# Rescheduling the shared PSUM bank's users within each step of a pipelined cross-attention block written in raw Bass

A Trainium2 kernel in raw Bass, reviewed for correctness before it was run.

## The reference

~~~python
import numpy as np
import jax
import jax.numpy as jnp
def _softmax(x, axis=-1):
    return jax.nn.softmax(x, axis=axis)
def _gelu(x):
    return jax.nn.gelu(x, approximate=True)
def _silu(x):
    return jax.nn.silu(x)
def _sigmoid(x):
    return jax.nn.sigmoid(x)
def _layernorm(x, axis=-1, eps=1e-05):
    m = jnp.mean(x, axis=axis, keepdims=True)
    v = jnp.var(x, axis=axis, keepdims=True)
    return (x - m) / jnp.sqrt(v + eps)
def _scatter_add(tgt, idx, src, axis=0):
    return tgt.at[idx].add(src)
def _segment_sum(src, seg, n):
    return jax.ops.segment_sum(src, seg, n)
kernel_name = 'mk_xattn_seq_d1_seqx_r8_93e95c'
def setup_inputs(seed: int=0):
    np.random.seed(seed)
    _w = jnp.asarray
    def _rec_inputs():
        import jax
        import jax.numpy as jnp
        _rk = jax.random.key(seed)
        x = -0.0002928 + 1 * jax.random.normal(jax.random.fold_in(_rk, 1), (16, 256, 128), jnp.float32)
        _lenS = 256 - jax.random.randint(jax.random.fold_in(_rk, 7), (16,), 0, max(1, 256 // 4) + 1, jnp.int32)
        _lenS2 = 64 - jax.random.randint(jax.random.fold_in(_rk, 8), (16,), 0, max(1, 64 // 4) + 1, jnp.int32)
        _ctx_1024P = jax.random.normal(jax.random.fold_in(_rk, 11), (16, 16, 128), jnp.float32)
        _ctx_1024c = jax.random.dirichlet(jax.random.fold_in(_rk, 511), 0.3 * jnp.ones((16,), jnp.float32), (16, 64))
        _ctx_1024t = jnp.einsum('bsk,bkd->bsd', _ctx_1024c, _ctx_1024P)
        _ctx_1024t = _ctx_1024t * jax.lax.rsqrt(jnp.mean(jnp.square(_ctx_1024t)) + 1e-12) * 0.953939
        ctx_1024 = -1.39393e-06 + 0.999914 * (_ctx_1024t + 0.3 * jax.random.normal(jax.random.fold_in(_rk, 611), (16, 64, 128), jnp.float32))
        _validS = jnp.arange(256)[None, :] < _lenS[:, None]
        _validS2 = jnp.arange(64)[None, :] < _lenS2[:, None]
        _causal = jnp.tril(jnp.ones((256, 256), dtype=bool))
        mask_BxSxS2_bk0 = jnp.logical_not(jnp.broadcast_to(_validS2[:, None, :], (16, 256, 64)))
        return (x, ctx_1024, mask_BxSxS2_bk0)
    x, ctx_1024, mask_BxSxS2_bk0 = _rec_inputs()
    def _L0_xattn_setup():
        import jax, jax.numpy as jnp
        import numpy as np
        EPS = 1e-05
        def layer_norm(x, w, b):
            mu = jnp.mean(x, axis=-1, keepdims=True)
            var = jnp.var(x, axis=-1, keepdims=True)
            return (x - mu) * jax.lax.rsqrt(var + EPS) * w + b
        key = jax.random.key(seed)
        ks = jax.random.split(key, 12)
        B, N, M, C = (2, 256, 256, 128)
        H = 16
        hid = 4 * C
        s = lambda d: 1.0 / np.sqrt(d)
        return {'x': jax.random.normal(ks[0], (B, N, C), jnp.float32), 'context': jax.random.normal(ks[1], (B, M, C), jnp.float32), 'xa_mask': jax.random.bernoulli(ks[2], 0.1, (B, N, M)), 'qn_w': jnp.ones((C,), jnp.float32), 'qn_b': jnp.zeros((C,), jnp.float32), 'cn_w': jnp.ones((C,), jnp.float32), 'cn_b': jnp.zeros((C,), jnp.float32), 'n2_w': jnp.ones((C,), jnp.float32), 'n2_b': jnp.zeros((C,), jnp.float32), 'q_w': jax.random.normal(ks[3], (C, C), jnp.float32) * s(C), 'kv_w': jax.random.normal(ks[4], (C, 2 * C), jnp.float32) * s(C), 'proj_w': jax.random.normal(ks[5], (C, C), jnp.float32) * s(C), 'proj_b': jnp.zeros((C,), jnp.float32), 'fc1_w': jax.random.normal(ks[6], (C, hid), jnp.float32) * s(C), 'fc1_b': jnp.zeros((hid,), jnp.float32), 'fc2_w': jax.random.normal(ks[7], (hid, C), jnp.float32) * s(hid), 'fc2_b': jnp.zeros((C,), jnp.float32)}
    _L0_xattn_all = _L0_xattn_setup()
    _L0_xattn_in = {k: v for k, v in _L0_xattn_all.items() if k in ('qn_w', 'qn_b', 'cn_w', 'cn_b', 'n2_w', 'n2_b', 'q_w', 'kv_w', 'proj_w', 'proj_b', 'fc1_w', 'fc1_b', 'fc2_w', 'fc2_b')}
    del _L0_xattn_all
    return {'x': x, 'ctx_1024': ctx_1024, 'mask_BxSxS2_bk0': mask_BxSxS2_bk0, 'L0_xattn_qn_w': _L0_xattn_in['qn_w'], 'L0_xattn_qn_b': _L0_xattn_in['qn_b'], 'L0_xattn_cn_w': _L0_xattn_in['cn_w'], 'L0_xattn_cn_b': _L0_xattn_in['cn_b'], 'L0_xattn_n2_w': _L0_xattn_in['n2_w'], 'L0_xattn_n2_b': _L0_xattn_in['n2_b'], 'L0_xattn_q_w': _L0_xattn_in['q_w'], 'L0_xattn_kv_w': _L0_xattn_in['kv_w'], 'L0_xattn_proj_w': _L0_xattn_in['proj_w'], 'L0_xattn_proj_b': _L0_xattn_in['proj_b'], 'L0_xattn_fc1_w': _L0_xattn_in['fc1_w'], 'L0_xattn_fc1_b': _L0_xattn_in['fc1_b'], 'L0_xattn_fc2_w': _L0_xattn_in['fc2_w'], 'L0_xattn_fc2_b': _L0_xattn_in['fc2_b']}
def reference(x, ctx_1024, mask_BxSxS2_bk0, L0_xattn_qn_w, L0_xattn_qn_b, L0_xattn_cn_w, L0_xattn_cn_b, L0_xattn_n2_w, L0_xattn_n2_b, L0_xattn_q_w, L0_xattn_kv_w, L0_xattn_proj_w, L0_xattn_proj_b, L0_xattn_fc1_w, L0_xattn_fc1_b, L0_xattn_fc2_w, L0_xattn_fc2_b):
    import jax
    import jax.numpy as jnp
    def _L0_xattn_ref(x, context, xa_mask, qn_w, qn_b, cn_w, cn_b, n2_w, n2_b, q_w, kv_w, proj_w, proj_b, fc1_w, fc1_b, fc2_w, fc2_b):
        import jax, jax.numpy as jnp
        import numpy as np
        EPS = 1e-05
        def layer_norm(x, w, b):
            mu = jnp.mean(x, axis=-1, keepdims=True)
            var = jnp.var(x, axis=-1, keepdims=True)
            return (x - mu) * jax.lax.rsqrt(var + EPS) * w + b
        B, N, C = x.shape
        M = context.shape[1]
        H = 16
        D = C // H
        scale = D ** (-0.5)
        xq = layer_norm(x, qn_w, qn_b)
        ctx = layer_norm(context, cn_w, cn_b)
        q = (xq @ q_w).reshape(B, N, H, D)
        kv = (ctx @ kv_w).reshape(B, M, 2, H, D)
        k, v = (kv[:, :, 0], kv[:, :, 1])
        attn = jnp.einsum('bnhd,bmhd->bhnm', q, k) * scale
        neg = -jnp.finfo(attn.dtype).max
        attn = jnp.where(xa_mask[:, None, :, :], neg, attn)
        attn = jax.nn.softmax(attn, axis=-1)
        out = jnp.einsum('bhnm,bmhd->bnhd', attn, v).reshape(B, N, C)
        out = out @ proj_w + proj_b
        x = x + out
        h = layer_norm(x, n2_w, n2_b)
        h = jax.nn.gelu(h @ fc1_w + fc1_b, approximate=False) @ fc2_w + fc2_b
        return x + h
    x = _L0_xattn_ref(x, ctx_1024, mask_BxSxS2_bk0, L0_xattn_qn_w, L0_xattn_qn_b, L0_xattn_cn_w, L0_xattn_cn_b, L0_xattn_n2_w, L0_xattn_n2_b, L0_xattn_q_w, L0_xattn_kv_w, L0_xattn_proj_w, L0_xattn_proj_b, L0_xattn_fc1_w, L0_xattn_fc1_b, L0_xattn_fc2_w, L0_xattn_fc2_b)
    return x
_drawn_inputs = setup_inputs
def setup_inputs(seed=0):
    import zlib
    import numpy as np
    out = dict(_drawn_inputs(seed))
    spreads = {'L0_xattn_qn_w': (1.0, 0.2),
     'L0_xattn_qn_b': (0.0, 0.407),
     'L0_xattn_cn_w': (1.0, 0.2),
     'L0_xattn_cn_b': (0.0, 0.1),
     'L0_xattn_n2_w': (1.0, 0.2),
     'L0_xattn_n2_b': (0.0, 0.1),
     'L0_xattn_proj_b': (0.0, 0.1),
     'L0_xattn_fc1_b': (0.0, 0.1),
     'L0_xattn_fc2_b': (0.0, 0.1)}
    factors = {}
    for name, (base, spread) in spreads.items():
        noise = np.random.default_rng([zlib.crc32(name.encode()), seed]).standard_normal(out[name].shape)
        drawn = base * np.exp(spread * noise) if base else spread * noise
        out[name] = jnp.asarray(drawn.astype(out[name].dtype))
    for name, factor in factors.items():
        out[name] = (out[name] * factor).astype(out[name].dtype)
    return out
~~~

## The kernel before

This version failed with a data race:

~~~text
PsumBankConflict: PSUM bank conflict (core 0): Activation READ(bank7) and the earlier PE WRITE(bank7) both use PSUM bank 7, partitions 0-31, and nothing orders them: the earlier instruction is PE instruction #56 and engine Activation is only synchronized with PE instructions through #54. Two engines may not access one 2048-byte PSUM bank within the same 32-partition quadrant at the same time, reads included and whether or not their bytes overlap (here partitions 0-127 on PE and 0-95 on Activation): the bank is one single-ported RAM per partition and the hardware does not arbitrate. On trn2 the NEFF runs to completion and NRT reports TRAINIUM_NC_ERROR_TYPE_PSUM_COLLISION (NRT_EXEC_COMPLETED_WITH_ERR, code 1004), a colliding read can return corrupted data and a colliding Activation or DVE write is mostly dropped; measured for every pairing of a PE write, an Activation read or write and a DVE read or write in one block, clean across quadrants and across banks. Order the two with a semaphore wait, or put them on different banks. (neuron-cc's scheduler fences such pairs, in a pass concourse does not run; Tile serializes the accesses to each PSUM bank.)
Prior Instruction I-1446 :  PE Matmult out=[dt.float32@bank7_set+128:[[512, 128], [1, 128]]] in=[dt.float32@ident_set:[[128, 128], [1, 128]], dt.float32@xn0_set+128:[[256, 128], [1, 128]]] start_tensor_calc=True stop_tensor_calc=True is_transpose=True tile_size=(128, 128) tile_position=(0, 0)  update:S[xt_tr]++1
[cut]
~~~

~~~python
from contextlib import ExitStack
import numpy as np
import concourse.bass as bass
from concourse import mybir
F32 = mybir.dt.float32
F32R = mybir.dt.float32r
BF16 = mybir.dt.bfloat16
ALU = mybir.AluOpType
ACT = mybir.ActivationFunctionType
AX = mybir.AxisListType
P = 128
B, N, M, C = 16, 256, 64, 128
H = 16
D = C // H
HID = 4 * C
EPS = 1e-5
SCALE = float(D) ** -0.5
BIG = float(2.0 ** 96)
G = 4
HG = H // G
R = HG * D
TB = N // P
NT = B * TB
NC = B * M // P
NPAIR = H // 2
MC = M + 2 * H
KH = HID // P
CH = 4
NCH = NT // CH
WQ, WK, WV, WP, W1, W2 = 0, C, 2 * C, 3 * C, 4 * C, 4 * C + HID
WCOLS = W2 + HID
def ds(start, size):
    return bass.ds(start, size)
def xattn_block(nc, x, ctx_in, mask, weights, vecs, rows, ident_in, identb_in, hsel_in, vsel_in,
                rsel_in, out):
    stack = ExitStack()
    with stack:
        def sb(name, shape, dt):
            return stack.enter_context(nc.sbuf_tensor(name, shape, dt))
        def sem(name):
            return stack.enter_context(nc.semaphore(name))
        bank = [stack.enter_context(nc.psum_tensor(f"bank{n}", [P, 512], F32)) for n in range(8)]
        w = sb("w", [P, WCOLS], F32)
        vec = sb("vec", [P, 6 + KH], F32)
        row = sb("row", [P, 2, C], F32)
        ident = sb("ident", [P, P], F32)
        identb = sb("identb", [P, P], BF16)
        hsel = sb("hsel", [P, HG], F32)
        vsel = sb("vsel", [P, 2, R], F32)
        rsel = sb("rsel", [MC, NPAIR, P], BF16)
        xs = sb("xs", [P, NT, C], F32)
        x1 = sb("x1", [P, NT, C], F32)
        wq = sb("wq", [P, C], F32)
        wk = sb("wk", [P, C], F32)
        wv = sb("wv", [P, C], F32)
        w1 = sb("w1", [P, HID], F32)
        w1hl = sb("w1hl", [P, 2, HID], F32R)
        b1 = sb("b1", [P, KH], F32)
        pb = sb("pb", [P, C], F32)
        fold = sb("fold", [P, 2, P], F32)
        fcol = sb("fcol", [P, 3], F32)
        ones = sb("ones", [P, P], F32)
        cs = sb("cs", [P, NC, C], F32)
        cn = sb("cn", [P, NC, C], F32)
        ct = sb("ct", [P, B, 2, M], F32)
        khl = sb("khl", [P, 2, B * M], F32R)
        ks = sb("ks", [P, G, B * M], F32R)
        vraw = sb("vraw", [P, B, C], F32)
        mkw = sb("mkw", [P, NT, M // 4], mybir.dt.int32)
        mk = mkw[:, :, :].bitcast(mybir.dt.uint8)
        maskbig = sb("maskbig", [P, NT, M], BF16)
        effm = sb("effm", [P, NT, M], BF16)
        allm = sb("allm", [P, NT], F32)
        NS = NC + NT
        stats = sb("stats", [P, NS, 6], F32)
        sa = sb("sa", [P, NS], F32)
        sd = sb("sd", [P, NS], F32)
        sq = sb("sq", [P, NS], F32)
        mean = sb("mean", [P, NS], F32)
        var = sb("var", [P, NS], F32)
        std = sb("std", [P, NS], F32)
        rstd = sb("rstd", [P, NS], F32)
        shift = sb("shift", [P, NS], F32)
        ln_done, nr_done, dr_done = sem("ln_done"), sem("nr_done"), sem("dr_done")
        stats2 = sb("stats2", [P, NT, 6], F32)
        xn = [sb(f"xn{p}", [P, TB, C], F32) for p in range(2)]
        xt = sb("xt", [P, N], F32)
        qhl = [sb(f"qhl{p}", [P, 2, N], F32R) for p in range(2)]
        qs = [sb(f"qs{p}", [P, G, N], F32R) for p in range(2)]
        kbd = [sb(f"kbd{p}", [P, G, HG, M], F32R) for p in range(2)]
        vbd = [sb(f"vbd{p}", [P, G, 2, R], F32) for p in range(2)]
        mc = [sb(f"mc{p}", [P, TB, MC], BF16) for p in range(2)]
        cmax = sb("cmax", [P, TB, H], F32)
        mct = [sb(f"mct{p}", [MC, N], BF16) for p in range(2)]
        pt = [sb(f"pt{p}", [P, NPAIR, N], F32) for p in range(2)]
        lnd = sb("lnd", [P, N], F32)
        rden = sb("rden", [P, N], F32)
        nr = sb("nr", [P, N], F32)
        dr = sb("dr", [P, N], F32)
        on = [sb(f"on{p}", [P, N], F32) for p in range(2)]
        h2 = [sb(f"h2{p}", [P, CH, C], F32) for p in range(2)]
        hhl = [sb(f"hhl{p}", [P, 2, CH * P], F32R) for p in range(2)]
        gl = [sb(f"gl{p}", [P, KH, CH * P], F32) for p in range(2)]
        x1b = [sb(f"x1b{p}", [P, CH, C], F32) for p in range(2)]
        yo = [sb(f"yo{p}", [P, CH, C], F32) for p in range(2)]
        s_bank = bank[0:4]
        t_bank = bank[4:6]
        od = bank[6]
        misc = bank[7]
        ld_w, ld_v, ld_c, ld_m = sem("ld_w"), sem("ld_v"), sem("ld_c"), sem("ld_m")
        ld_x = [sem(f"ld_x{n}") for n in range(4)]
        dve = sem("dve_chain")
        wfold_in, qfold_mm, wready, bfold_mm, bv_copied, pb_mm = (
            sem("wfold_in"), sem("qfold_mm"), sem("wready"), sem("bfold_mm"), sem("bv_copied"), sem("pb_mm"))
        var_ready, std_ready, scales_ready = sem("var_ready"), sem("std_ready"), sem("scales_ready")
        cn_ready, ct_tr, ct_ready, k_mm, k_hi, k_split, ks_loaded = (
            sem("cn_ready"), sem("ct_tr"), sem("ct_ready"), sem("k_mm"), sem("k_hi"), sem("k_split"),
            sem("ks_loaded"))
        v_mm, v_ready, mask_ready, pb_ready = sem("v_mm"), sem("v_ready"), sem("mask_ready"), sem("pb_ready")
        xn_done, xt_tr, xt_done, q_mm, qhi_done, qlo_done = (
            sem("xn_done"), sem("xt_tr"), sem("xt_done"), sem("q_mm"), sem("qhi_done"), sem("qlo_done"))
        qs_free = sem("qs_free")
        qs_loaded = [sem("qs_loaded0"), sem("qs_loaded1")]
        kbd_done, vbd_done, mcm_done, xb_done = sem("kbd_done"), sem("vbd_done"), sem("mcm_done"), sem("xb_done")
        s_mm, s_red, chi_done, clo_done, mct_tr, mct_done = (
            sem("s_mm"), sem("s_red"), sem("chi_done"), sem("clo_done"), sem("mct_tr"), sem("mct_done"))
        t_mm, exp_done, od_mm, rden_done, on_done, pj_mm, x1_done, st2_done = (
            sem("t_mm"), sem("exp_done"), sem("od_mm"), sem("rden_done"), sem("on_done"), sem("pj_mm"),
            sem("x1_done"), sem("st2_done"))
        var2_ready, std2_ready, h2_done, h2_tr, hhi_done, hlo_done, f1_mm, gelu_done, y_mm, y_done = (
            sem("var2_ready"), sem("std2_ready"), sem("h2_done"), sem("h2_tr"), sem("hhi_done"),
            sem("hlo_done"), sem("f1_mm"), sem("gelu_done"), sem("y_mm"), sem("y_done"))
        x1b_done = sem("x1b_done")
        yo_free = [sem("yo_free0"), sem("yo_free1")]
        block = stack.enter_context(nc.Block())
        def has(b):
            return not isinstance(b, int) or 0 <= b < B
        def hasc(j):
            return not isinstance(j, int) or 0 <= j < NCH
        def wait(eng, s, value):
            if not isinstance(value, int) or value > 0:
                eng.wait_ge(s, value)
        def value(eng, v):
            return v if isinstance(v, int) else eng.snap(v)
        def steps(eng, step):
            for i in range(2):
                step(i, i)
            with eng.Fori(0, 5) as t:
                step(2 * t + 2, 0)
                step(2 * t + 3, 1)
            for i in range(12, B + 2):
                step(i, i % 2)
        def chunk_steps(eng, step):
            for j in range(2):
                step(j, j)
            with eng.Fori(0, 2) as t:
                step(2 * t + 2, 0)
                step(2 * t + 3, 1)
            for j in range(6, NCH + 1):
                step(j, j % 2)
        @block.sync
        def _(sp):
            sp.sem_inc(qs_free, 2)
            for par in range(2):
                sp.sem_inc(yo_free[par], 16)
            sp.dma_start(cs[:, :, :], ctx_in.rearrange("(u e) m c -> (e m) u c", e=2)).then_inc(ld_c, 16)
            sp.dma_start(w[:, :], weights).then_inc(ld_w, 16)
            sp.dma_start(vec[:, :], vecs).then_inc(ld_v, 16)
            sp.dma_start(ident[:, :], ident_in).then_inc(ld_v, 16)
            xv = x.rearrange("b (t p) c -> p (b t) c", p=P)
            for n in range(4):
                sp.dma_start(xs[:, 8 * n:8 * n + 8, :], xv[:, 8 * n:8 * n + 8, :]).then_inc(ld_x[n], 16)
            sp.wait_ge(k_split, 2)
            for s in range(4):
                sp.dma_start(ks[R * s:R * s + R, :, :].bitcast(F32), khl[:, s % 2, :].bitcast(F32))\
                  .then_inc(ks_loaded, 16)
            def slots(b, par):
                sp.wait_ge(qs_free, b + 1)
                sp.wait_ge(qhi_done, b + 1)
                for s in range(2):
                    sp.dma_start(qs[par][R * s:R * s + R, :, :].bitcast(F32), qhl[par][:, 0, :].bitcast(F32))\
                      .then_inc(qs_loaded[par], 16)
                sp.wait_ge(qlo_done, b + 1)
                for s in range(2, 4):
                    sp.dma_start(qs[par][R * s:R * s + R, :, :].bitcast(F32), qhl[par][:, 1, :].bitcast(F32))\
                      .then_inc(qs_loaded[par], 16)
            slots(0, 0)
            slots(1, 1)
            with sp.Fori(0, B // 2 - 1) as t:
                slots(2 * t + 2, 0)
                slots(2 * t + 3, 1)
            ov = out.rearrange("b (t p) c -> p (b t) c", p=P)
            def store(j, par):
                first, ready = value(sp, CH * j), value(sp, j + 1)
                sp.wait_ge(y_done, ready)
                sp.dma_start(ov[:, ds(first, CH), :], yo[par][:, :, :]).then_inc(yo_free[par], 16)
            with sp.Fori(0, NCH // 2) as t:
                store(2 * t, 0)
                store(2 * t + 1, 1)
            for par in range(2):
                sp.wait_ge(yo_free[par], 16 * (NCH // 2) + 16)
        @block.gpsimd
        def _(pool):
            pool.dma_start(mkw[:, :, :], mask).then_inc(ld_m, 16)
            pool.dma_start(identb[:, :].bitcast(mybir.dt.uint16), identb_in).then_inc(ld_m, 16)
            pool.dma_start(row[:, :, :], rows.partition_broadcast(P)).then_inc(ld_m, 16)
            pool.dma_start(hsel[:, :], hsel_in).then_inc(ld_m, 16)
            pool.dma_start(vsel[:, :, :], vsel_in).then_inc(ld_m, 16)
            pool.dma_start(rsel[:, :, :].bitcast(mybir.dt.uint16), rsel_in).then_inc(ld_m, 16)
            pool.wait_ge(ld_m, 96)
            def prepare(b, par):
                wait(pool, t_mm, 4 * (b - 1))
                nc.gpsimd.tensor_tensor(
                    kbd[par][:, :, :, :],
                    ks[:, :, ds(M * b, M)].bitcast(F32).unsqueeze(2).to_broadcast([P, G, HG, M]),
                    hsel[:, :].unsqueeze(1).unsqueeze(3).to_broadcast([P, G, HG, M]), ALU.mult)\
                    .then_inc(kbd_done, 1)
                wait(pool, mct_tr, b - 1)
                nc.gpsimd.tensor_copy(mc[par][:, :, 0:M], maskbig[:, ds(TB * b, TB), :]).then_inc(mcm_done, 1)
                nc.gpsimd.tensor_tensor(
                    x1[:, ds(TB * b, TB), :], xs[:, ds(TB * b, TB), :],
                    pb[:, :].unsqueeze(1).to_broadcast([P, TB, C]), ALU.add).then_inc(xb_done, 1)
            def prepare_v(b, par):
                wait(pool, od_mm, b - 1)
                nc.gpsimd.tensor_tensor(
                    vbd[par][:, :, :, :],
                    vraw[:, ds(b, 1), :].rearrange("p o (q r) -> p (o q) r", q=G).unsqueeze(2)
                    .to_broadcast([P, G, 2, R]),
                    vsel[:, :, :].unsqueeze(1).to_broadcast([P, G, 2, R]), ALU.mult).then_inc(vbd_done, 1)
            pool.wait_ge(ks_loaded, 64)
            pool.wait_ge(mask_ready, 1)
            pool.wait_ge(v_ready, 4)
            pool.wait_ge(pb_ready, 1)
            for n in range(4):
                pool.wait_ge(ld_x[n], 16)
            prepare(0, 0)
            prepare(1, 1)
            prepare_v(0, 0)
            prepare(2, 0)
            prepare_v(1, 1)
            with pool.Fori(0, (B - 4) // 2) as t:
                prepare(2 * t + 3, 1)
                prepare_v(2 * t + 2, 0)
                prepare(2 * t + 4, 0)
                prepare_v(2 * t + 3, 1)
            prepare(B - 1, 1)
            prepare_v(B - 2, 0)
            prepare_v(B - 1, 1)
            def residual(j, par):
                pool.wait_ge(x1_done, B)
                wait(pool, y_done, j - 1)
                nc.gpsimd.tensor_tensor(
                    x1b[par][:, :, :], x1[:, ds(CH * j, CH), :],
                    row[:, 1:2, :].to_broadcast([P, CH, C]), ALU.add).then_inc(x1b_done, 1)
            residual(0, 0)
            residual(1, 1)
            with pool.Fori(0, NCH // 2 - 1) as t:
                residual(2 * t + 2, 0)
                residual(2 * t + 3, 1)
        @block.scalar
        def _(act):
            act.wait_ge(var_ready, 1)
            nc.scalar.activation(std[:, :], var[:, :], ACT.Sqrt).then_inc(std_ready, 1)
            for n in range(2):
                act.wait_ge(ct_tr, n + 1)
                for e in range(2):
                    last = nc.scalar.activation(ct[:, 8 * n:8 * n + 8, e, :],
                                                s_bank[n][:, :].rearrange("p (b m) -> p b m", m=M), ACT.Copy)
                last.then_inc(ct_ready, 1)
            for n in range(2):
                act.wait_ge(k_mm, n + 1)
                act.wait_ge(wready, 4)
                nc.scalar.activation(khl[:, 0, 512 * n:512 * n + 512], s_bank[2 + n][:, :], ACT.Identity,
                                     bias=fcol[:, 1:2]).then_inc(k_hi, 1)
            act.wait_ge(scales_ready, 1)
            def normalise(b, par):
                wait(act, xt_tr, b - 1)
                for t in range(TB):
                    last = nc.scalar.activation(
                        xn[par][:, t, :], xs[:, ds(TB * b + t, 1), :].squeeze(1), ACT.Identity,
                        bias=shift[:, ds(NC + TB * b + t, 1)], scale=rstd[:, ds(NC + TB * b + t, 1)])
                last.then_inc(xn_done, 1)
            def x_copied(b):
                act.wait_ge(xt_tr, b + 1)
                nc.scalar.activation(xt[:, :], misc[:, 0:N], ACT.Copy).then_inc(xt_done, 1)
            def q_high(b, par):
                act.wait_ge(q_mm, b + 1)
                if not isinstance(b, int) or b >= 2:
                    act.wait_ge(qs_loaded[par], 64 * (b // 2) if isinstance(b, int) else 32 * (b - par))
                nc.scalar.activation(qhl[par][:, 0, :], misc[:, 0:N], ACT.Copy).then_inc(qhi_done, 1)
            def inverse(b):
                act.wait_ge(od_mm, b + 1)
                nc.scalar.activation(lnd[:, :], od[:, N:2 * N], ACT.Ln).then_inc(ln_done, 1)
                act.wait_ge(ln_done, b + 1)
                nc.scalar.activation(rden[:, :], lnd[:, :], ACT.Exp, scale=-1.0).then_inc(rden_done, 1)
            def mct_copied(b, par):
                act.wait_ge(mct_tr, b + 1)
                nc.scalar.activation(mct[par][:, :], misc[0:MC, 0:N // 2].bitcast(BF16), ACT.Copy)\
                    .then_inc(mct_done, 1)
            for b in range(3):
                if b < 2:
                    normalise(b, b)
                    x_copied(b)
                    q_high(b, b)
            for n in range(4):
                act.wait_ge(v_mm, n + 1)
                nc.scalar.activation(vraw[:, 4 * n:4 * n + 4, :], s_bank[n][:, :].rearrange("p (b c) -> p b c", c=C),
                                     ACT.Copy).then_inc(v_ready, 1)
            normalise(2, 0)
            mct_copied(0, 0)
            def step(i, par):
                if has(i + 2):
                    x_copied(i + 2)
                for k in range(4):
                    if has(i):
                        if k == 0:
                            wait(act, od_mm, i - 1)
                        act.wait_ge(t_mm, 4 * i + k + 1)
                        nc.scalar.activation(pt[par][:, 2 * k:2 * k + 2, :],
                                             t_bank[k % 2][:, :].rearrange("p (j n) -> p j n", j=2),
                                             ACT.Exp, scale=SCALE).then_inc(exp_done, 1)
                    if k == 0 and has(i + 2):
                        q_high(i + 2, par)
                    if k == 2 and has(i + 3):
                        normalise(i + 3, 1 - par)
                if has(i + 1):
                    mct_copied(i + 1, 1 - par)
                if has(i - 1):
                    inverse(i - 1)
            steps(act, step)
            act.wait_ge(var2_ready, 1)
            nc.scalar.activation(std[:, 0:NT], var[:, 0:NT], ACT.Sqrt).then_inc(std2_ready, 1)
            def h_high(j, par):
                act.wait_ge(h2_tr, j + 1)
                wait(act, f1_mm, KH * (j - 1))
                nc.scalar.activation(hhl[par][:, 0, :], od[:, :], ACT.Copy).then_inc(hhi_done, 1)
            h_high(0, 0)
            def mlp(j, par):
                for k in range(KH):
                    if hasc(j):
                        if k == 0:
                            wait(act, y_mm, j - 1)
                        act.wait_ge(f1_mm, KH * j + k + 1)
                        nc.scalar.activation(gl[par][:, k, :], s_bank[k][:, :], ACT.Gelu, bias=b1[:, k:k + 1])\
                            .then_inc(gelu_done, 1)
                    if k == 1 and hasc(j + 1):
                        h_high(j + 1, 1 - par)
            chunk_steps(act, mlp)
        @block.vector
        def _(v):
            chain = [0]
            def link(ins):
                chain[0] += 1
                ins.then_inc(dve, 1)
                v.wait_ge(dve, chain[0])
            def variance(st, n, ready):
                nc.vector.tensor_tensor(sa[:, 0:n], st[:, 0:n, 2], st[:, 0:n, 5], ALU.add)
                nc.vector.tensor_tensor(mean[:, 0:n], st[:, 0:n, 1], st[:, 0:n, 4], ALU.add)
                link(nc.vector.tensor_tensor(sd[:, 0:n], st[:, 0:n, 1], st[:, 0:n, 4], ALU.subtract))
                nc.vector.tensor_scalar(mean[:, 0:n], mean[:, 0:n], 0.5, None, ALU.mult)
                nc.vector.tensor_scalar(sa[:, 0:n], sa[:, 0:n], 1.0 / C, EPS, ALU.mult, ALU.add)
                link(nc.vector.scalar_tensor_tensor(sq[:, 0:n], sd[:, 0:n], 0.25, sd[:, 0:n], ALU.mult, ALU.mult))
                nc.vector.tensor_tensor(var[:, 0:n], sq[:, 0:n], sa[:, 0:n], ALU.add).then_inc(ready, 1)
            nc.vector.memset(ones[:, :], 1.0)
            v.wait_ge(ld_c, 16)
            for u in range(NC):
                nc.vector.bn_stats(stats[:, u, :], cs[:, u, :])
            for t in range(NT):
                if t % 8 == 0:
                    v.wait_ge(ld_x[t // 8], 16)
                last = nc.vector.bn_stats(stats[:, NC + t, :], xs[:, t, :])
            link(last)
            variance(stats, NS, var_ready)
            v.wait_ge(ld_w, 16)
            v.wait_ge(ld_v, 32)
            link(nc.vector.tensor_tensor(fcol[:, 0:1], vec[:, 1:2], vec[:, 0:1], ALU.subtract))
            nc.vector.tensor_scalar(fold[:, 0, :], ones[:, :], fcol[:, 0:1], 1.0 / C, ALU.mult, ALU.mult)\
                .then_inc(wfold_in, 1)
            nc.vector.tensor_scalar(wk[:, :], w[:, WK:WK + C], vec[:, 2:3], None, ALU.mult).then_inc(wready, 1)
            nc.vector.tensor_scalar(wv[:, :], w[:, WV:WV + C], vec[:, 2:3], None, ALU.mult).then_inc(wready, 1)
            v.wait_ge(ld_m, 96)
            link(nc.vector.tensor_reduce(allm[:, :], mk[:, :, :], AX.X, ALU.min))
            link(nc.vector.tensor_tensor(effm[:, :, :], allm[:, :].unsqueeze(2).to_broadcast([P, NT, M]),
                                         mk[:, :, :], ALU.subtract))
            nc.vector.tensor_scalar(maskbig[:, :, :], effm[:, :, :], BIG, None, ALU.mult).then_inc(mask_ready, 1)
            link(nc.vector.tensor_scalar(allm[:, :], allm[:, :], -1.0, 1.0, ALU.mult, ALU.add))
            v.wait_ge(std_ready, 1)
            link(nc.vector.reciprocal(rstd[:, :], std[:, :]))
            for u in range(NC):
                last = nc.vector.tensor_scalar(cn[:, u, :], cs[:, u, :], mean[:, u:u + 1], rstd[:, u:u + 1],
                                               ALU.subtract, ALU.mult)
                if u % 4 == 3:
                    last.then_inc(cn_ready, 1)
            link(nc.vector.tensor_tensor(rstd[:, NC:NS], rstd[:, NC:NS], allm[:, :], ALU.mult))
            nc.vector.tensor_tensor(shift[:, NC:NS], mean[:, NC:NS], rstd[:, NC:NS], ALU.mult)
            link(nc.vector.memset(sq[:, 0:1], 0.0))
            nc.vector.tensor_tensor(shift[:, NC:NS], allm[:, :], shift[:, NC:NS], ALU.subtract)\
                .then_inc(scales_ready, 1)
            v.wait_ge(qfold_mm, 1)
            nc.vector.scalar_tensor_tensor(wq[:, :], w[:, WQ:WQ + C], vec[:, 0:1], misc[:, 0:C],
                                           ALU.mult, ALU.add).then_inc(wready, 1)
            v.wait_ge(bfold_mm, 1)
            nc.vector.tensor_tensor(b1[:, :], od[:, 2:2 + KH], vec[:, 6:6 + KH], ALU.add)
            nc.vector.tensor_scalar(fold[:, 1, :], ones[:, :], od[:, 1:2], None, ALU.mult).then_inc(bv_copied, 1)
            nc.vector.tensor_copy(fcol[:, 1:2], od[:, 0:1]).then_inc(wready, 1)
            v.wait_ge(pb_mm, 1)
            nc.vector.tensor_tensor(pb[:, :], misc[:, 128:128 + C], row[:, 0, :], ALU.add).then_inc(pb_ready, 1)
            for n in range(2):
                v.wait_ge(k_hi, n + 1)
                nc.vector.scalar_tensor_tensor(
                    khl[:, 1, 512 * n:512 * n + 512], s_bank[2 + n][:, :], fcol[:, 1:2],
                    khl[:, 0, 512 * n:512 * n + 512].bitcast(F32), ALU.add, ALU.subtract).then_inc(k_split, 1)
            def q_low(b, par):
                v.wait_ge(qhi_done, b + 1)
                nc.vector.tensor_tensor(qhl[par][:, 1, :], misc[:, 0:N], qhl[par][:, 0, :].bitcast(F32),
                                        ALU.subtract).then_inc(qlo_done, 1)
            def maxima(b, k):
                t, half = k // 2, k % 2
                v.wait_ge(s_mm, 4 * b + k + 1)
                nc.vector.tensor_reduce(cmax[:, t, 8 * half:8 * half + 8],
                                        s_bank[k][:, :].rearrange("p (h m) -> p h m", m=M), AX.X, ALU.max)\
                    .then_inc(s_red, 1)
            def max_parts(b, par):
                v.wait_ge(s_red, 4 * b + 4)
                wait(v, mct_tr, b - 1)
                nc.vector.tensor_scalar(mc[par][:, :, M:M + H], cmax[:, :, :], -1.0, None, ALU.mult)\
                    .then_inc(chi_done, 1)
                v.wait_ge(chi_done, b + 1)
                nc.vector.scalar_tensor_tensor(mc[par][:, :, M + H:MC], cmax[:, :, :], -1.0,
                                               mc[par][:, :, M:M + H], ALU.mult, ALU.subtract)\
                    .then_inc(clo_done, 1)
            def add_residual(b):
                v.wait_ge(pj_mm, b + 1)
                v.wait_ge(xb_done, b + 1)
                nc.vector.tensor_tensor(x1[:, ds(TB * b, TB), :], x1[:, ds(TB * b, TB), :],
                                        misc[:, 0:N].rearrange("p (t c) -> p t c", t=TB),
                                        ALU.subtract).then_inc(x1_done, 1)
            def quotient(b, par):
                v.wait_ge(rden_done, b + 1)
                nc.vector.tensor_tensor(nr[:, :], od[:, 0:N], rden[:, :], ALU.mult).then_inc(nr_done, 1)
                nc.vector.tensor_tensor(dr[:, :], od[:, N:2 * N], rden[:, :], ALU.mult).then_inc(dr_done, 1)
                v.wait_ge(nr_done, b + 1)
                v.wait_ge(dr_done, b + 1)
                nc.vector.scalar_tensor_tensor(on[par][:, :], dr[:, :], 2.0, nr[:, :], ALU.subtract, ALU.mult)\
                    .then_inc(on_done, 1)
            def row_stats(b):
                v.wait_ge(x1_done, b + 1)
                for t in range(TB):
                    last = nc.vector.bn_stats(stats2[:, ds(TB * b + t, 1), :].squeeze(1),
                                              x1[:, ds(TB * b + t, 1), :].squeeze(1))
                last.then_inc(st2_done, 1)
            q_low(0, 0)
            q_low(1, 1)
            for k in range(4):
                maxima(0, k)
            max_parts(0, 0)
            def step(i, par):
                for k in range(4):
                    if has(i + 1):
                        maxima(i + 1, k)
                    if k == 0 and has(i + 2):
                        q_low(i + 2, par)
                    if k == 1 and has(i - 2):
                        add_residual(i - 2)
                if has(i + 1):
                    max_parts(i + 1, 1 - par)
                if has(i - 1):
                    quotient(i - 1, 1 - par)
                if has(i - 2):
                    row_stats(i - 2)
            steps(v, step)
            v.wait_ge(st2_done, B)
            variance(stats2, NT, var2_ready)
            v.wait_ge(std2_ready, 1)
            link(nc.vector.reciprocal(rstd[:, 0:NT], std[:, 0:NT]))
            def normalise(j, par):
                wait(v, h2_tr, j - 1)
                for t in range(CH):
                    last = nc.vector.tensor_scalar(
                        h2[par][:, t, :], x1[:, ds(CH * j + t, 1), :].squeeze(1), mean[:, ds(CH * j + t, 1)],
                        rstd[:, ds(CH * j + t, 1)], ALU.subtract, ALU.mult)
                last.then_inc(h2_done, 1)
            def h_low(j, par):
                v.wait_ge(hhi_done, j + 1)
                nc.vector.tensor_tensor(hhl[par][:, 1, :], od[:, :], hhl[par][:, 0, :].bitcast(F32),
                                        ALU.subtract).then_inc(hlo_done, 1)
            def result(j, par):
                v.wait_ge(y_mm, j + 1)
                v.wait_ge(x1b_done, j + 1)
                v.wait_ge(yo_free[par], 16 * (j // 2 + 1) if isinstance(j, int) else 8 * (j - par) + 16)
                nc.vector.tensor_tensor(yo[par][:, :, :], t_bank[par][:, :].rearrange("p (t c) -> p t c", t=CH),
                                        x1b[par][:, :, :], ALU.add).then_inc(y_done, 1)
            normalise(0, 0)
            link(nc.vector.tensor_scalar(w1[:, :], w[:, W1:W1 + HID], vec[:, 4:5], None, ALU.mult))
            link(nc.vector.tensor_copy(w1hl[:, 0, :], w1[:, :]))
            nc.vector.tensor_tensor(w1hl[:, 1, :], w1[:, :], w1hl[:, 0, :].bitcast(F32), ALU.subtract)
            h_low(0, 0)
            normalise(1, 1)
            def mlp(j, par):
                if hasc(j + 1):
                    h_low(j + 1, 1 - par)
                if hasc(j + 2):
                    normalise(j + 2, par)
                if hasc(j - 1):
                    result(j - 1, 1 - par)
            chunk_steps(v, mlp)
        @block.tensor
        def _(pe):
            def mm(o, lhsT, rhs, start, stop, **kw):
                return nc.tensor.matmul(o, lhsT, rhs, start=start, stop=stop, **kw)
            pe.wait_ge(ld_w, 16)
            pe.wait_ge(ld_v, 32)
            mm(od[:, 0:1], w[:, WK:WK + C], vec[:, 3:4], True, True)
            mm(od[:, 1:2], w[:, WV:WV + C], vec[:, 3:4], True, True)
            for k in range(KH):
                last = mm(od[:, 2 + k:3 + k], w[:, W1 + P * k:W1 + P * k + P], vec[:, 5:6], True, True)
            last.then_inc(bfold_mm, 1)
            pe.wait_ge(wfold_in, 1)
            mm(misc[:, 0:C], fold[:, 0, :], w[:, WQ:WQ + C], True, True).then_inc(qfold_mm, 1)
            for n in range(2):
                pe.wait_ge(cn_ready, n + 1)
                for u in range(4):
                    last = nc.tensor.transpose(s_bank[n][:, P * u:P * u + P], cn[:, 4 * n + u, :], ident[:, :])
                last.then_inc(ct_tr, 1)
            pe.wait_ge(wready, 2)
            for n in range(2):
                pe.wait_ge(ct_ready, n + 1)
                mm(s_bank[2 + n][:, :], wk[:, :], ct[:, 8 * n:8 * n + 8, 0, :], True, True).then_inc(k_mm, 1)
            pe.wait_ge(bv_copied, 1)
            mm(misc[:, 128:128 + C], fold[:, 1, :], w[:, WP:WP + C], True, True).then_inc(pb_mm, 1)
            pe.wait_ge(pb_ready, 1)
            def x_transposed(b, par):
                pe.wait_ge(xn_done, b + 1)
                for t in range(TB):
                    last = nc.tensor.transpose(misc[:, P * t:P * t + P], xn[par][:, t, :], ident[:, :])
                last.then_inc(xt_tr, 1)
            def project_q(b):
                pe.wait_ge(xt_done, b + 1)
                mm(misc[:, 0:N], wq[:, :], xt[:, :], True, True).then_inc(q_mm, 1)
            def scores_for_max(b, k, par):
                t, half = k // 2, k % 2
                if k == 0:
                    pe.wait_ge(kbd_done, b + 1)
                    pe.wait_ge(mcm_done, b + 1)
                    pe.wait_ge(qs_loaded[par], 64 * (b // 2 + 1) if isinstance(b, int) else 32 * (b - par) + 64)
                wait(pe, s_red, 4 * (b - 1) + k + 1)
                mm(s_bank[k][:, :], identb[:, :], mc[par][:, t, 0:M].unsqueeze(1).to_broadcast([P, 8, M]),
                   True, False)
                for e in range(2):
                    g = 2 * half + e
                    last = mm(s_bank[k][:, 256 * e:256 * e + 256], qs[par][:, g, P * t:P * t + P],
                              kbd[par][:, g, :, :], False, e == 1)
                last.then_inc(s_mm, 1)
            def max_transposed(b, par):
                pe.wait_ge(clo_done, b + 1)
                for t in range(TB):
                    last = nc.tensor.transpose(misc[0:MC, 64 * t:64 * t + 64].bitcast(BF16), mc[par][:, t, :],
                                               identb[:, :])
                last.then_inc(mct_tr, 1)
            def scores(b, k, par):
                if k == 0:
                    pe.wait_ge(mct_done, b + 1)
                wait(pe, exp_done, 4 * b + k - 1)
                for a in range(2):
                    o = t_bank[k % 2][:, N * a:N * a + N]
                    qk = mm(o, kbd[par][:, k, 2 * a:2 * a + 2, :], qs[par][:, k, :], True, False)
                    if k == 3 and a == 1:
                        qk.then_inc(qs_free, 1)
                    last = mm(o, rsel[:, 2 * k + a, :], mct[par][:, :], False, True)
                last.then_inc(t_mm, 1)
            def weighted(par, lhs, off, a):
                for q in range(G):
                    last = mm(od[R * q:R * q + R, off:off + N], lhs(q, a), pt[par][:, 2 * q + a, :],
                              a == 0, a == 1, tile_position=(0, R * q))
                return last
            def numerator(b, par):
                pe.wait_ge(exp_done, 4 * b + 4)
                pe.wait_ge(vbd_done, b + 1)
                wait(pe, on_done, b)
                for a in range(2):
                    weighted(par, lambda q, a: vbd[par][:, q, a, :], 0, a)
            def denominator(b, par, a):
                last = weighted(par, lambda q, a: vsel[:, a, :], N, a)
                if a == 1:
                    last.then_inc(od_mm, 1)
            def project(b, par):
                pe.wait_ge(on_done, b + 1)
                for t in range(TB):
                    last = mm(misc[:, P * t:P * t + P], on[par][:, P * t:P * t + P], w[:, WP:WP + C], True, True)
                last.then_inc(pj_mm, 1)
            pe.wait_ge(wready, 4)
            for b in range(2):
                x_transposed(b, b)
                project_q(b)
                pe.wait_ge(qlo_done, b + 1)
            for n in range(4):
                if n < 2:
                    pe.wait_ge(ct_ready, 2)
                else:
                    pe.wait_ge(k_split, 2)
                for e in range(4):
                    b = 4 * n + e
                    last = mm(s_bank[n][:, C * e:C * e + C],
                              ct[:, b, :, :], wv[:, :], True, True)
                last.then_inc(v_mm, 1)
            pe.wait_ge(v_ready, 4)
            for k in range(4):
                scores_for_max(0, k, 0)
            max_transposed(0, 0)
            def step(i, par):
                if has(i + 2):
                    x_transposed(i + 2, par)
                for k in range(4):
                    if has(i):
                        scores(i, k, par)
                    if k == 0 and has(i + 2):
                        project_q(i + 2)
                    if has(i + 1):
                        scores_for_max(i + 1, k, 1 - par)
                    if k == 1 and has(i - 2):
                        if has(i + 2):
                            pe.wait_ge(qlo_done, i + 3)
                        project(i - 2, par)
                if has(i - 1):
                    numerator(i - 1, 1 - par)
                    denominator(i - 1, 1 - par, 0)
                if has(i - 2):
                    wait(pe, x1_done, i - 1)
                elif has(i + 2):
                    pe.wait_ge(qlo_done, i + 3)
                if has(i + 1):
                    max_transposed(i + 1, 1 - par)
                if has(i - 1):
                    denominator(i - 1, 1 - par, 1)
            steps(pe, step)
            def h_transposed(j, par):
                pe.wait_ge(h2_done, j + 1)
                wait(pe, hlo_done, j)
                for t in range(CH):
                    last = nc.tensor.transpose(od[:, P * t:P * t + P], h2[par][:, t, :], ident[:, :])
                last.then_inc(h2_tr, 1)
            pe.wait_ge(on_done, B)
            h_transposed(0, 0)
            def fc1(j, k, par):
                if k == 0:
                    pe.wait_ge(hlo_done, j + 1)
                wait(pe, gelu_done, KH * (j - 1) + k + 1)
                o = s_bank[k][:, :]
                mm(o, w1hl[:, 0, P * k:P * k + P], hhl[par][:, 0, :], True, False)
                mm(o, w1hl[:, 0, P * k:P * k + P], hhl[par][:, 1, :], False, False)
                mm(o, w1hl[:, 1, P * k:P * k + P], hhl[par][:, 0, :], False, True).then_inc(f1_mm, 1)
            def fc2(j, par):
                pe.wait_ge(gelu_done, KH * j + KH)
                wait(pe, y_done, j)
                for t in range(CH):
                    for k in range(KH):
                        last = mm(t_bank[par][:, C * t:C * t + C], gl[par][:, k, P * t:P * t + P],
                                  w[:, W2 + C * k:W2 + C * k + C], k == 0, k == KH - 1)
                last.then_inc(y_mm, 1)
            def mlp(j, par):
                for k in range(KH):
                    if hasc(j):
                        fc1(j, k, par)
                    if k == 1 and hasc(j + 1):
                        h_transposed(j + 1, 1 - par)
                if hasc(j - 1):
                    fc2(j - 1, 1 - par)
            chunk_steps(pe, mlp)
def bf16_bits(ones):
    return np.where(ones == 1, 0x3F80, 0).astype(np.uint16)
def constants():
    ident = np.eye(P, dtype=np.float32)
    hsel = np.zeros((P, HG), np.float32)
    for p in range(P):
        hsel[p, (p % R) // D] = 1
    vsel = np.zeros((P, 2, R), np.float32)
    for p in range(P):
        for a in range(2):
            h = 2 * a + p // M
            vsel[p, a, D * h:D * h + D] = 1
    rsel = np.zeros((MC, NPAIR, P), np.float32)
    for j in range(NPAIR):
        for e in range(2):
            for m in range(M):
                rsel[m, j, M * e + m] = 1
            for part in range(2):
                rsel[M + H * part + 2 * j + e, j, M * e:M * e + M] = 1
    return ident, bf16_bits(ident), hsel, vsel, bf16_bits(rsel)
def by_slot_row(w):
    return w.reshape(C, G, R).transpose(0, 2, 1).reshape(C, C)
def kernel(**inputs):
    import concourse.bacc as bacc
    from concourse.bass_utils import run_bass_kernel_spmd
    a = {k.replace("L0_xattn_", ""): np.asarray(v) for k, v in inputs.items()}
    mask = np.ascontiguousarray(a["mask_BxSxS2_bk0"].reshape(NT, P, M).transpose(1, 0, 2)).view(np.int32)
    fc2 = a["fc2_w"].reshape(KH, P, C).transpose(1, 0, 2).reshape(P, HID)
    weights = np.concatenate([by_slot_row(a["q_w"]), by_slot_row(a["kv_w"][:, :C]), a["kv_w"][:, C:], a["proj_w"],
                              a["fc1_w"], fc2], axis=1)
    vecs = np.stack([a["qn_w"], a["qn_b"], a["cn_w"], a["cn_b"], a["n2_w"], a["n2_b"],
                     *a["fc1_b"].reshape(KH, P)], axis=1)
    rows = np.stack([a["proj_b"], a["fc2_b"]])
    ident, identb, hsel, vsel, rsel = constants()
    arrays = {"x": a["x"], "ctx": a["ctx_1024"], "mask": mask, "weights": weights, "vecs": vecs, "rows": rows,
              "ident": ident, "identb": identb, "hsel": hsel, "vsel": vsel, "rsel": rsel}
    arrays = {k: np.ascontiguousarray(v) for k, v in arrays.items()}
    nc = bacc.Bacc("TRN2", target_bir_lowering=False, num_devices=1)
    aps = [nc.dram_tensor(f"in_{k}", v.shape, mybir.dt.from_np(v.dtype), kind="ExternalInput").ap()
           for k, v in arrays.items()]
    out = nc.dram_tensor("out", (B, N, C), F32, kind="ExternalOutput").ap()
    xattn_block(nc, *aps, out)
    r = run_bass_kernel_spmd(nc, [{f"in_{k}": v for k, v in arrays.items()}], core_ids=[0])
    return r.results[0]["out"]
~~~

## The change

Bank 7 (`misc`) serves five jobs in turn: the transpose of normalised x, the query projection, the output projection, the transpose of the mask-and-maxima tile, and the setup folds. The change moves the transpose of x for batch i+2 behind the first score matmuls of batch i, where TensorE has already waited for `mct_done`. The later users each move one slot down: query projection and split to k = 1, output projection and residual add to k = 2. ScalarE, VectorE and TensorE get matching reorderings, so the software pipeline keeps its depth.

~~~diff
--- before.py
+++ after.py
@@ -308,10 +308,8 @@
                                      ACT.Copy).then_inc(v_ready, 1)
             normalise(2, 0)
             mct_copied(0, 0)
             def step(i, par):
-                if has(i + 2):
-                    x_copied(i + 2)
                 for k in range(4):
                     if has(i):
                         if k == 0:
                             wait(act, od_mm, i - 1)
@@ -319,8 +317,10 @@
                         nc.scalar.activation(pt[par][:, 2 * k:2 * k + 2, :],
                                              t_bank[k % 2][:, :].rearrange("p (j n) -> p j n", j=2),
                                              ACT.Exp, scale=SCALE).then_inc(exp_done, 1)
                     if k == 0 and has(i + 2):
+                        x_copied(i + 2)
+                    if k == 1 and has(i + 2):
                         q_high(i + 2, par)
                     if k == 2 and has(i + 3):
                         normalise(i + 3, 1 - par)
                 if has(i + 1):
@@ -457,11 +457,11 @@
             def step(i, par):
                 for k in range(4):
                     if has(i + 1):
                         maxima(i + 1, k)
-                    if k == 0 and has(i + 2):
+                    if k == 1 and has(i + 2):
                         q_low(i + 2, par)
-                    if k == 1 and has(i - 2):
+                    if k == 2 and has(i - 2):
                         add_residual(i - 2)
                 if has(i + 1):
                     max_parts(i + 1, 1 - par)
                 if has(i - 1):
@@ -607,18 +607,18 @@
             for k in range(4):
                 scores_for_max(0, k, 0)
             max_transposed(0, 0)
             def step(i, par):
-                if has(i + 2):
-                    x_transposed(i + 2, par)
                 for k in range(4):
                     if has(i):
                         scores(i, k, par)
                     if k == 0 and has(i + 2):
+                        x_transposed(i + 2, par)
+                    if k == 1 and has(i + 2):
                         project_q(i + 2)
                     if has(i + 1):
                         scores_for_max(i + 1, k, 1 - par)
-                    if k == 1 and has(i - 2):
+                    if k == 2 and has(i - 2):
                         if has(i + 2):
                             pe.wait_ge(qlo_done, i + 3)
                         project(i - 2, par)
                 if has(i - 1):
~~~

## The check

The check is the build for the chip, then a run in the instruction-level simulator with its race detector on. The run must end, and the outputs must be finite and agree with the reference within bounds. The ways it can end:

A. it passes
B. a data race: two accesses to the same memory (SBUF, PSUM or DRAM) that nothing orders, a PSUM bank conflict among them
C. a semaphore race: a wait that different increments can meet, or an increment or clear that is not ordered with a wait and can change what the wait sees
D. deadlock or hang: instructions wait on each other for ever, whether the build finds the cycle, the simulator stops, or the run times out
E. NaN or inf turns up in an output or on the way
F. wrong values: finite, but they differ from the reference by more than the check allows
G. a read of memory that was never written or still holds another tile's data, or an access out of bounds
H. the build refuses the kernel: no space, an operand or instruction that the hardware rules do not allow, or a check of the builder such as low-precision accumulation
I. the chip stops the program with an error

## The review, before the run

The earlier failure was `x_transposed(2)` writing bank 7 while ScalarE's `mct_copied(0, 0)` read it. The Trainium skill ("PSUM — Partial Sum Buffer") says two engines may not share a bank and 32-partition quadrant unordered, even for two reads. Every use of `misc` therefore needs an edge.

**Bank 7, step i**
- `scores(i, 0)` waits `mct_done >= i+1`, so `x_transposed(i+2)` follows `mct_copied(i)`. VectorE's last reads are covered by the previous step's `wait(pe, x1_done, i - 1)` and `qlo_done` waits.
- `x_copied(i+2)` waits `xt_tr >= i+3`, and `project_q(i+2)` waits `xt_done >= i+3`.
- `q_high` waits `q_mm`, and `q_low` waits `qhi_done`, so the two reads are ordered.
- `project(i-2)` at k = 2 waits `qlo_done >= i+3`. `add_residual` waits `pj_mm >= i-1`.
- `max_transposed(i+1)` follows `x1_done >= i-1`. In steps 0 and 1 it follows `qlo_done >= i+3` through the `elif`.
- Steps 14 and 15 have no q work, and `mct_done` covers `project`. In steps 16 and 17 the last mct copy (batch 15) was already waited for in step 15, and `x1_done` orders consecutive projections.

**Deadlock with the new order**
- `x_transposed(i+2)` needs `normalise(i+2)`, which ScalarE runs at k = 2 of step i-1, or in the prologue for i = 0.
- ScalarE's `x_copied` follows Exp(i,0), whose matmuls precede the transpose. `q_high` follows Exp(i,1), and `scores(i, 1)` precedes `project_q`.
- VectorE reaches `q_low` after `maxima(i+1, 1)`. TensorE issues that score group before it waits for `qlo_done` at k = 2.
- `add_residual` needs `project`, which needs `on_done >= i-1` from `quotient(i-2)` in step i-1. No cycle appears.

**Other banks**
- `s_bank[k]` is guarded by `s_red` at 4(b-1)+k+1, and `t_bank` by `exp_done` at 4b+k-1.
- `od`: the numerator waits `on_done >= b`, which also covers ScalarE's Ln read through `rden_done`. The denominator's two halves straddle only a bank 7 transpose, so no `start` clears their written-bits.

**SBUF reuse**
- `xt`: ScalarE has seen `q_mm` for the previous batch before overwriting it.
- `xn`: `xt_tr >= b-1` frees the same-parity tile.
- `qhl`: `qs_loaded` at 64·(b//2), and the symbolic 32·(b-par) agrees. `qs`: the initial 2 on `qs_free` plus one per batch proves `scores(b-2)` done.
- `kbd` waits `t_mm` 4(b-1), `vbd` waits `od_mm` b-1, and `mc` waits `mct_tr` b-1.
- `pt` waits `od_mm` i-1. `on` is safe through `pj_mm`, and `rden` through the chain `on_done` to `od_mm`.

**Same-engine reads after writes**
The Trainium skill ("VectorE: DVE Perf Modes") says the pipeline drain does not protect these. `chi_done`, `s_red`, `nr_done`, `dr_done`, `x1_done`, `st2_done`, `ln_done`, `k_hi` and `link` do.

**MLP tail, not reached by the earlier run**
- `od` is reused after `on_done >= 16` and between chunks after `hlo_done`.
- `hhl` is freed by `f1_mm` at 4(j-1), `gl` by `y_mm` j-1, `h2` by `h2_tr` j-1, and `x1b` by `y_done` j-1.
- `w1hl` completes before the `hlo_done` increment that TensorE waits on.
- `yo_free` ends at 16 + 4·16 = 80, the value the final wait asks for.
- Loop trips: steps 0–1, 2–11, 12–17; chunks 0–1, 2–5, 6–8; Pool batches 0–15. All counts match.

**Numerics**
The mask is -2^96, finite in bf16 and fp32. Scores subtract hi+lo maxima, so each denominator is near or above one before Ln. The sign in `(dr - 2) * nr` is undone by the subtract in `add_residual`. fc1 drops only the lo·lo term.

Shapes and dtypes are unchanged from a version that already built.

Least trusted: the unexercised steady state and tail, above all bank 7 between `project_q(i+2)` and `max_transposed(i+1)`. Every edge there was found.

A 0.80, B 0.07, C 0.02, D 0.03, E 0.01, F 0.05, G 0.01, H 0.005, I 0.005

Forecast: A

## The result

The version passed the check.

## Why

The earlier failure names the gap. TensorE's matmuls and transposes before the batch steps count out as follows: bias folds 6, query fold 1, context transposes 8, keys 2, `pb` 1, two prologue batches 6, values 16, `scores_for_max` 12, `max_transposed(0, 0)` 2. That is 54. `x_transposed(2)` is then #55 and #56, which fits the printed #56, its operand `xn0` and its output offset 128. ScalarE's read of partitions 0-95 is `mct_copied(0, 0)`. ScalarE knew TensorE through #54, the transpose that raised `mct_tr`. TensorE then wrote bank 7 again with no wait on that reader.

**The cure.** `x_transposed(i + 2, par)` now stands after `scores(i, k, par)` at k = 0. That call contains `pe.wait_ge(mct_done, b + 1)`, and `mct_done` is raised by the copy itself. Whenever `has(i + 2)` holds, `has(i)` holds too, so no trip skips the wait. In the version that failed the transpose stood above the loop, before that wait.

**The rest of bank 7.**
- The transpose is read after `xt_tr`, and the projection overwrites it after `xt_done`.
- ScalarE reads the projection after `q_mm`, and VectorE after `qhi_done`.
- `project(i - 2)` follows `pe.wait_ge(qlo_done, i + 3)` through step 13. From step 14 the waits on `mct_done` and `x1_done` stand before it.
- `max_transposed` follows `wait(pe, x1_done, i - 1)`, or in steps 0 and 1 the `elif` wait on `qlo_done`. `max_transposed` also waits for `clo_done`, which VectorE raises in `max_parts(i + 1)` after `q_low(i + 2)` in its own order, so by tracing the `elif` is a second edge (not run).
- Before step 0, the prologue's `pe.wait_ge(qlo_done, b + 1)` closes batches 0 and 1.

**No cycle.** On VectorE `q_low` comes after `maxima(i + 1, 1)`. On TensorE `scores_for_max(i + 1, 1)` comes before the k = 2 wait on `qlo_done`, so each engine is fed before it stops.

Two slips would close a cycle from step 2 on (not run):
- - With `q_low` at k = 3, VectorE would wait in `add_residual(i - 2)` at k = 2 for `pj_mm`, raised by `project`, which stands after TensorE's wait on `qlo_done`.
- With `q_low` at k = 2 and `add_residual` left at k = 1, VectorE would wait for `pj_mm` before reaching `q_low`. TensorE would wait for `qlo_done` before issuing `project`.

**Other reuse.** `s_bank` is held by `s_red`, `t_bank` by `exp_done`, and `od` by `on_done`. Between the two denominator halves stands only a bank 7 transpose, so no `start` in bank 6 clears their bits.

The evidence does not settle whether moving the query and output projections one slot later was needed. No run moves only the transpose of x. By tracing, that smaller change also has every edge, so the extra shift looks like added slack (not run). The pass gives no time and no margin of error.

## On a chip

The pass does not show how far the chip's table results for `ACT.Ln`, `ACT.Exp` and `ACT.Gelu` move the output; the Trainium skill ("ScalarE: Activation LUTs") measures exp off by up to 165 ULP on trn2. Nothing shown gives the margin by which the check was met, or a run time on a chip.

## The review in hindsight

The forecast was right. The deciding step was "`scores(i, 0)` waits `mct_done >= i+1`, so `x_transposed(i+2)` follows `mct_copied(i)`", because that is exactly the edge the earlier run lacked. The walk through the remaining users of the bank, and the check that TensorE issues the score group of `maxima(i+1, 1)` before it stops on `qlo_done`, spoke against outcomes B and D.

Three places were thinner than they read. For VectorE's last reads before the transpose, the review cites "the previous step's" waits, but step 0 has no previous step. The line that covers it is the prologue's `pe.wait_ge(qlo_done, b + 1)`, which went unquoted.

It named the two instructions of the earlier conflict without counting to #54 and #56, which would have supported it.

"`w1hl` completes before the `hlo_done` increment" quotes no line. The second write to `w1hl` has no increment of its own, and the claim rests on a later VectorE instruction completing after it. The run accepted that.

## What to carry to other kernels

When one PSUM bank serves several jobs in turn, list its users in each engine's order and check that every use is ordered after each earlier use by another engine, reads against reads included. Before a write, look for a wait raised by the last reader, or by something ordered after it, rather than by the last writer. A semaphore raised by the producing matmul tells the reader it may start; it does not tell TensorE that the reader has finished. When a writer is moved behind an existing wait, recheck the first and last trips, where the guarding call may be skipped, and confirm that each engine issues what the others need before it stops.
